# A change to a kernel

A Trainium2 kernel in Tile. Each change is traced through the code before it is run; then its result is given, and at the end why.

## The inputs

From the reference program:

~~~python
kernel_name = 'mk_conv_seq_d2_conv_nchw64_1c07f4'
~~~

The reference program's inputs, by name, type and shape:

~~~text
x: float32 [8, 64, 128, 128]
L0_conv_row_in_w: float32 [256, 64]
L0_conv_row_conv_w: float32 [128, 1, 4]
L0_conv_row_conv_b: float32 [128]
L0_conv_row_xp_w: float32 [36, 128]
L0_conv_row_dt_w: float32 [128, 4]
L0_conv_row_dt_b: float32 [128]
L0_conv_row_A_log: float32 [128, 16]
L0_conv_row_D: float32 [128]
L0_conv_row_out_w: float32 [64, 128]
L0_conv_col_in_w: float32 [256, 64]
L0_conv_col_conv_w: float32 [128, 1, 4]
L0_conv_col_conv_b: float32 [128]
L0_conv_col_xp_w: float32 [36, 128]
L0_conv_col_dt_w: float32 [128, 4]
L0_conv_col_dt_b: float32 [128]
L0_conv_col_A_log: float32 [128, 16]
L0_conv_col_D: float32 [128]
L0_conv_col_out_w: float32 [64, 128]
L0_conv_gn_w: float32 [64]
L0_conv_gn_b: float32 [64]
L1_conv_origin_weight: float32 [73728]
L1_conv_P_weight: float32 [40, 73728]
L1_conv_new_param: float32 [40]
L1_conv_bn1_gamma: float32 [64]
L1_conv_bn1_beta: float32 [64]
L1_conv_bn2_gamma: float32 [64]
L1_conv_bn2_beta: float32 [64]
~~~

## The kernel

This version passes the check below.

~~~python
from contextlib import ExitStack
import numpy as np
import concourse.bass as bass
import concourse.tile as tile
from concourse import mybir
from concourse._compat import with_exitstack
F32 = mybir.dt.float32
AF = mybir.ActivationFunctionType
ALU = mybir.AluOpType
PSUM = bass.MemoryType.PSUM
DRAM = bass.MemoryType.DRAM
P = 128
C = 64
W = 128
HH = W // 2
N = 512
SEQ = N // W
NCH = W // SEQ
NS = 16
NQ = 4
NG = 4
NTAP = 4
EPS = 1e-5
LAG = 4
GPS = (2, 5, 9, 12, 15)
@with_exitstack
def tile_mamba2d_then_resblock(ctx: ExitStack, tc: tile.TileContext, x, par, gn, p_w, o_w, new_p, bn, cst, out):
    nc = tc.nc
    B = x.shape[0]
    FREE = HH * W
    NT = FREE // N
    const = ctx.enter_context(tc.tile_pool(name="const", bufs=1))
    dram = ctx.enter_context(tc.tile_pool(name="dram", bufs=1, space=DRAM))
    x1_d = dram.tile([B, P, FREE], F32, name="x1_d")
    c1_d = dram.tile([B, P, FREE], F32, name="c1_d")
    c2_d = dram.tile([B, P, FREE], F32, name="c2_d")
    w2_d = dram.tile([P, 2, 3, P], F32, name="w2_d")
    st1_d = dram.tile([P, B, NT, 6], F32, name="st1_d")
    def load(shape, src, name):
        t = const.tile(shape, F32, name=name)
        nc.sync.dma_start(out=t, in_=src)
        return t
    gmat = load([P, P], cst["gmat"], "gmat")
    gnw = load([P, 1], gn[0], "gnw")
    gnb = load([P, 1], gn[1], "gnb")
    bnp = [load([P, 1], v, f"bn{i}") for i, v in enumerate(bn)]
    w1 = const.tile([P, 2, 3, P], F32, name="w1")
    fold = const.tile([P, 32], F32, name="fold")
    wt = []
    with tc.tile_pool(name="prep", bufs=2) as prep, tc.tile_pool(name="prep_ps", bufs=2, space=PSUM) as prep_ps:
        ident = prep.tile([P, P], F32, name="ident", bufs=1)
        nc.sync.dma_start(out=ident, in_=cst["ident"])
        iv = ident.rearrange("p (c n) -> p n c", n=4)
        nc.vector.tensor_add(fold, iv[:, 0, :], iv[:, 1, :])
        nc.vector.tensor_add(fold, fold, iv[:, 2, :])
        nc.vector.tensor_add(fold, fold, iv[:, 3, :])
        for o, p in enumerate(par):
            inw = prep.tile([P, 2 * P], F32, name="inw")
            for hf in range(2):
                nc.sync.dma_start(out=inw[hf * C : (hf + 1) * C, :], in_=p["in_wT"])
            cw = prep.tile([P, NTAP, P], F32, name="cw")
            nc.scalar.dma_start(out=cw, in_=p["conv_wT"].partition_broadcast(P))
            wc = const.tile([P, 2, NTAP, P], F32, name=f"wc{o}")
            wz = const.tile([P, 2, P], F32, name=f"wz{o}")
            nc.vector.memset(wc, 0.0)
            nc.vector.memset(wz, 0.0)
            for hf in range(2):
                h = slice(hf * C, (hf + 1) * C)
                for j in range(NTAP):
                    nc.vector.tensor_mul(wc[h, hf, j, :], inw[h, 0:P], cw[h, j, :])
                nc.vector.tensor_copy(wz[h, hf, :], inw[h, P : 2 * P])
            xpr = prep.tile([4, P], F32, name="xpr")
            nc.sync.dma_start(out=xpr, in_=p["xp_w"][0:4, :])
            dtw = prep.tile([4, P], F32, name="dtw")
            nc.sync.dma_start(out=dtw, in_=p["dt_wT"])
            wd_ps = prep_ps.tile([P, P], F32, name="wd_ps")
            nc.tensor.matmul(wd_ps, xpr, dtw, start=True, stop=True)
            wd = const.tile([P, P], F32, name=f"wd{o}")
            nc.vector.tensor_copy(wd, wd_ps)
            xpT = const.tile([P, 4 + 2 * NS], F32, name=f"xpT{o}")
            nc.scalar.dma_start(out=xpT, in_=p["xp_wT"])
            wb = const.tile([P, NG, 32, 4], F32, name=f"wb{o}")
            for g in range(NG):
                nc.vector.tensor_copy(
                    wb[:, g], xpT[:, 4 + 4 * g : 8 + 4 * g].unsqueeze(1).to_broadcast([P, 32, 4])
                )
            A = const.tile([P, NQ, NG], F32, name=f"A{o}")
            av = p["A_log"].rearrange("(q c) (g n) -> q g c n", c=32, n=4)
            with nc.allow_non_contiguous_dma(reason="a few hundred elements, once"):
                for q in range(NQ):
                    for g in range(NG):
                        nc.scalar.dma_start(out=A[:, q, g : g + 1], in_=av[q, g].unsqueeze(2))
            nc.scalar.activation(A, A, AF.Exp)
            nc.vector.tensor_scalar(A, A, -1.0, None, ALU.mult)
            owT = prep.tile([P, C], F32, name="owT")
            nc.scalar.dma_start(out=owT, in_=p["out_wT"])
            wo = const.tile([P, 2, C], F32, name=f"wo{o}")
            for hf in range(2):
                nc.vector.tensor_scalar(wo[:, hf, :], owT, 0.25, None, ALU.mult)
            dcol = prep.tile([P, 1], F32, name="dcol")
            nc.sync.dma_start(out=dcol, in_=p["D"])
            dg = const.tile([P, P], F32, name=f"dg{o}")
            nc.vector.tensor_scalar(dg, ident, dcol, None, ALU.mult)
            wt.append(
                dict(
                    wc=wc, wz=wz, wd=wd, wb=wb.rearrange("p g c n -> p (g c n)"), wbc=xpT[:, 4:], A=A, wo=wo,
                    conv_b=load([P, 1], p["conv_b"], f"conv_b{o}"),
                    dt_b=load([P, 1], p["dt_b"], f"dt_b{o}"),
                    dg=dg,
                )
            )
        NPAR = p_w.shape[0]
        npb = prep.tile([P, NPAR], F32, name="npb", bufs=1)
        nc.sync.dma_start(out=npb, in_=new_p.partition_broadcast(P))
        osc = prep.tile([P, 1], F32, name="osc", bufs=1)
        nc.vector.memset(osc, 1.0)
        nc.vector.tensor_copy(osc[C:P, :], npb[C:P, NPAR - 1 : NPAR])
        wacc = prep.tile([P, 9, C], F32, name="wacc", bufs=1)
        wflat = wacc.rearrange("p k c -> p (k c)")
        nc.scalar.dma_start(out=wflat, in_=o_w)
        nc.vector.tensor_scalar(wflat, wflat, osc, None, ALU.mult)
        PB = 8
        for i0 in range(0, NPAR, PB):
            pt = prep.tile([P, PB, 9 * C], F32, name="pt")
            nc.sync.dma_start(out=pt, in_=p_w[i0 : i0 + PB].rearrange("i p f -> p i f"))
            for i in range(PB):
                nc.vector.scalar_tensor_tensor(
                    wflat, pt[:, i, :], npb[:, i0 + i : i0 + i + 1], wflat, ALU.mult, ALU.add
                )
        w2s = prep.tile([P, 2, 3, P], F32, name="w2s", bufs=1)
        for k, w in enumerate((w1, w2s)):
            nc.vector.memset(w, 0.0)
            for blk in range(2):
                for e in range(2):
                    for m in range(2):
                        kh = 2 * blk - e - m + 1
                        if 0 <= kh < 3:
                            nc.sync.dma_start(
                                out=w[e * C : (e + 1) * C, blk, :, m * C : (m + 1) * C],
                                in_=wacc[k * C : (k + 1) * C, 3 * kh : 3 * kh + 3, :],
                            )
        nc.sync.dma_start(out=w2_d, in_=w2s)
    def pooled(small, ps, mv, mat, tag):
        mean_ps, var_ps = ps
        nc.tensor.matmul(mean_ps, mat, mv[:, 0:1], start=True, stop=True)
        mean = small.tile([P, 1], F32, name=f"m_{tag}", tag="mean")
        nc.vector.tensor_copy(mean, mean_ps)
        dev = small.tile([P, 1], F32, name=f"d_{tag}", tag="dev")
        nc.vector.tensor_sub(dev, mv[:, 0:1], mean)
        v = small.tile([P, 1], F32, name=f"v_{tag}", tag="v")
        nc.vector.scalar_tensor_tensor(v, dev, dev, mv[:, 1:2], ALU.mult, ALU.add)
        nc.tensor.matmul(var_ps, mat, v, start=True, stop=True)
        ve = small.tile([P, 1], F32, name=f"ve_{tag}", tag="ve")
        nc.vector.tensor_scalar(ve, var_ps, EPS, None, ALU.add)
        sq = small.tile([P, 1], F32, name=f"sq_{tag}", tag="sq")
        nc.scalar.activation(sq, ve, AF.Sqrt)
        r = small.tile([P, 1], F32, name=f"r_{tag}", tag="r")
        nc.vector.reciprocal(r, sq)
        t = small.tile([P, 1], F32, name=f"t_{tag}", tag="t")
        nc.vector.tensor_mul(t, r, r)
        nc.vector.tensor_mul(t, t, ve)
        nc.vector.tensor_scalar(t, t, -0.5, 1.5, ALU.mult, ALU.add)
        nc.vector.tensor_mul(r, r, t)
        return mean, r
    def affine(small, mean, r, w, b, tag):
        s = small.tile([P, 1], F32, name=f"s_{tag}", tag="s")
        nc.vector.tensor_mul(s, r, w)
        t = small.tile([P, 1], F32, name=f"b_{tag}", tag="b")
        nc.vector.tensor_mul(t, mean, s)
        nc.vector.tensor_sub(t, b, t)
        return s, t
    with ExitStack() as st:
        big = st.enter_context(tc.tile_pool(name="big", bufs=1))
        rep = st.enter_context(tc.tile_pool(name="rep", bufs=2))
        unit = st.enter_context(tc.tile_pool(name="unit", bufs=8))
        work = st.enter_context(tc.tile_pool(name="work", bufs=2))
        small = st.enter_context(tc.tile_pool(name="small", bufs=2))
        scratch = st.enter_context(tc.tile_pool(name="scratch", bufs=2, space=DRAM))
        psa = st.enter_context(tc.tile_pool(name="psa", bufs=1, space=PSUM))
        psm = st.enter_context(tc.tile_pool(name="psm", bufs=1, space=PSUM))
        xt = big.tile([P, HH, W], F32, name="xt")
        xp = big.tile([P, HH, W], F32, name="xp")
        strips = []
        for k in range(2):
            strip = big.tile([P, SEQ + 1, W + 2], F32, name=f"strip{k}")
            nc.vector.memset(strip, 0.0)
            strips.append(strip)
        zeros = big.tile([P, 2, SEQ], F32, name="zeros")
        nc.vector.memset(zeros, 0.0)
        def load_image(b):
            xb = x[b].rearrange("p (h w) -> p h w", w=W)
            RB = HH // 8
            for k in range(8):
                nc.sync.dma_start(out=xt[:, k * RB : (k + 1) * RB, :], in_=xb[:, k * RB : (k + 1) * RB, :])
        def project(ps, lhsT, g, s, start, stop):
            ps = ps.rearrange("p (q t) -> p q t", t=W)
            if g["o"] == 0:
                hf, r = divmod(SEQ * g["i"], HH)
                lo, hi = max(s, 0), W + min(s, 0)
                nc.tensor.matmul(
                    ps[:, :, lo:hi], lhsT[hf], xt[:, r : r + SEQ, lo - s : hi - s], start=start, stop=stop
                )
                return
            for hf in range(2):
                lo, hi = max(hf * HH + s, 0), min((hf + 1) * HH + s, W)
                nc.tensor.matmul(
                    ps[:, :, lo:hi], lhsT[hf], g["xc"][:, :, lo - s - hf * HH : hi - s - hf * HH],
                    start=start and hf == 0, stop=stop and hf == 1, skip_group_check=True,
                )
        def prepare(g, before):
            w = wt[g["o"]]
            if g["o"] == 1:
                g["xc"] = work.tile([P, SEQ, HH], F32, name="xc", bufs=1)
                i = SEQ * g["i"]
                nc.scalar.copy(g["xc"], xt.rearrange("p h w -> p w h")[:, i : i + SEQ, :])
            yield
            cp = psm.tile([P, 2, N], F32, name="cp", tag="pt")
            for d in range(2):
                for s in range(NTAP):
                    j = NTAP - 1 - s
                    project(
                        cp[:, d, :], [w["wc"][:, 0, j, :], w["wc"][:, 1, j, :]], g,
                        s if d == 0 else -s, s == 0, s == NTAP - 1,
                    )
                    if s % 2:
                        yield
            u = work.tile([P, 2, N], F32, name="u")
            nc.scalar.activation(u, cp, AF.Silu, bias=w["conv_b"])
            if before is not None:
                nc.scalar.activation(before["sz"], before["sz"], AF.Silu)
            g["u"] = u
            yield
            dp = psm.tile([P, 2, N], F32, name="dp", tag="pt")
            for d in range(2):
                nc.tensor.matmul(dp[:, d, :], w["wd"], u[:, d, :], start=True, stop=True)
            yield
            nc.scalar.activation(dp, dp, AF.Softplus, bias=w["dt_b"])
            yield
            dd = g["dd"] = scratch.tile([2, 2, 32, NQ, N], F32, name="dd")
            def keep(k, v):
                for q in range(NQ):
                    nc.sync.dma_start(
                        out=dd[k, :, :, q, :].rearrange("d c t -> c d t"), in_=v[32 * q : 32 * (q + 1)]
                    )
            du = work.tile([P, 2, N], F32, name="du", tag="nat")
            nc.vector.tensor_mul(du, dp, u)
            dl = work.tile([P, 2, N], F32, name="dl", tag="nat")
            nc.scalar.copy(dl, dp)
            keep(1, du)
            keep(0, dl)
            yield
            bp = psm.tile([P, 2, N], F32, name="bp", tag="pt")
            for d in range(2):
                nc.tensor.matmul(bp[0 : 2 * NS, d, :], w["wbc"], u[:, d, :], start=True, stop=True)
            replicate(g, 0, 0)
            yield
            bc = work.tile([2 * NS, 2, N], F32, name="bc", tag="nat")
            nc.scalar.copy(bc, bp[0 : 2 * NS])
            bd = scratch.tile([2 * NS, 2, N], F32, name="bd")
            nc.sync.dma_start(out=bd, in_=bc)
            g["bd"] = bd
            replicate(g, 1, 0)
            yield
            replicate(g, 0, 1)
            yield
            zp = psa.tile([P, N], F32, name="zp", tag="b")
            project(zp, [w["wz"][:, 0, :], w["wz"][:, 1, :]], g, 0, True, True)
            g["sz"] = work.tile([P, N], F32, name="sz")
            nc.scalar.copy(g["sz"], zp)
            replicate(g, 1, 1)
            yield
        def replicate(g, half, d):
            for k, what in enumerate(("dl", "du")):
                t = rep.tile([P, 2, N], F32, name=what, bufs=5)
                src = g["dd"][k, d, :, 2 * half : 2 * half + 2, :].rearrange("c q t -> c (q t)")
                nc.sync.dma_start(
                    out=t.rearrange("p q t -> p (q t)"), in_=src.unsqueeze(1).to_broadcast([32, 4, 2 * N])
                )
                g[what, half, d] = t
        def where(r):
            ng, k = divmod(r, 4)
            return k % 2, ng, k // 2
        def c_rows(g, ng):
            t = rep.tile([P, 2, N], F32, name="c", bufs=2)
            src = g["bd"][NS + 4 * ng : NS + 4 * ng + 4].rearrange("n d t -> n (d t)")
            nc.sync.dma_start(out=t.rearrange("p d t -> p (d t)"), in_=src.partition_broadcast(32))
            g["c", ng] = t
        def b_tile(g, r):
            half, ng, d = where(r)
            t = rep.tile([P, N], F32, name="bt", bufs=3)
            nc.sync.dma_start(out=t, in_=g["bd"][4 * ng : 4 * ng + 4, d, :].partition_broadcast(32))
            g["bt", r] = t
        def b_rows(g, r):
            half, ng, d = where(r)
            pb = psa.tile([P, N], F32, name="pb", tag="b")
            nc.tensor.matmul(pb, wt[g["o"]]["wb"][:, P * ng : P * (ng + 1)], g["u"][:, d, :], start=True, stop=True)
            g["pb"] = pb
        def decay(g, r):
            half, ng, d = where(r)
            dA = g["dA", r] = psa.tile([P, 2, SEQ, W], F32, name=f"dA{half}")
            t, edge = (slice(1, W), 0) if d == 0 else (slice(0, W - 1), W - 1)
            nc.scalar.copy(dA[:, :, :, edge], zeros)
            dl = g["dl", half, d].rearrange("p q (s t) -> p q s t", t=W)
            for j in range(2):
                nc.scalar.activation(
                    dA[:, j, :, t], dl[:, j, :, t], AF.Exp, scale=wt[g["o"]]["A"][:, 2 * half + j, ng : ng + 1]
                )
        def drive(g, r):
            half, ng, d = where(r)
            s = unit.tile([P, 2, N], F32, name="s")
            engine, b = (nc.gpsimd, g.pop(("bt", r))) if r in GPS else (nc.vector, g["pb"])
            engine.tensor_mul(s, g["du", half, d], b.unsqueeze(1).to_broadcast([P, 2, N]))
            g["s", r] = s
        def scan(g, r):
            half, ng, d = where(r)
            a = g.pop(("dA", r)).rearrange("p j s t -> p (j s t)")
            s = g["s", r].rearrange("p j t -> p (j t)")
            if d == 0:
                nc.vector.tensor_tensor_scan(s, a, s, 0.0, ALU.mult, ALU.add)
            else:
                nc.vector.tensor_tensor_scan(s[:, ::-1], a[:, ::-1], s[:, ::-1], 0.0, ALU.mult, ALU.add)
        def weigh(g, r):
            half, ng, d = where(r)
            s, c = g["s", r], g["c", ng][:, d, :]
            nc.gpsimd.tensor_mul(s, s, c.unsqueeze(1).to_broadcast([P, 2, N]))
        def skip(g):
            g["yp"] = psa.tile([P, N], F32, name="yp")
            for d in range(2):
                nc.tensor.matmul(
                    g["yp"], wt[g["o"]]["dg"], g["u"][:, d, :], start=d == 0, stop=False, skip_group_check=True
                )
        def add_up(g, r):
            for half in range(2):
                s = g.pop(("s", r + half))
                for j in range(2):
                    q = 2 * half + j
                    nc.tensor.matmul(
                        g["yp"][32 * q : 32 * (q + 1), :], fold, s[:, j, :], start=False, stop=r == UN - 2,
                        skip_group_check=True,
                    )
        def gate(g):
            g["y"] = work.tile([P, N], F32, name="y", tag="tok", bufs=3)
            nc.vector.tensor_mul(g["y"], g["yp"], g["sz"])
        def emit(g):
            o, i, w = g["o"], g["i"], wt[g["o"]]
            op = psm.tile([P, 2, N], F32, name="op", tag="pt")[:, 0, :]
            nc.tensor.matmul(op, w["wo"].rearrange("p h c -> p (h c)"), g["y"], start=True, stop=True)
            yield
            o3 = op.rearrange("p (q t) -> p q t", t=W)
            if o == 0:
                hf, r = divmod(SEQ * i, HH)
                hs = slice(hf * C, (hf + 1) * C)
                nc.scalar.copy(xp[hs, r : r + SEQ, :], o3[hs])
            else:
                for hf in range(2):
                    hs = slice(hf * C, (hf + 1) * C)
                    v = xp[hs, :, SEQ * i : SEQ * (i + 1)].rearrange("p h w -> p w h")
                    nc.vector.tensor_add(v, o3[hs, :, hf * HH : (hf + 1) * HH], v)
                if i == 0:
                    stats[g["b"]] = small.tile([P, NCH, 6], F32, name="gst", bufs=1)
                nc.vector.bn_stats(stats[g["b"]][:, i, :], xp[:, :, SEQ * i : SEQ * (i + 1)])
            yield
        def normalize(b, stt):
            xf = xp.rearrange("p h w -> p (h w)")
            mv = small.tile([P, 2], F32, name="gmv")
            nc.vector.bn_aggr(mv, stt)
            ps = psm.tile([P, 2, N], F32, name="gps", tag="pt")
            mean, r = pooled(small, [ps[:, j, 0:1] for j in range(2)], mv, gmat, "gn")
            s, t = affine(small, mean, r, gnw, gnb, "gn")
            yield
            for k in range(NT):
                c = slice(N * k, N * (k + 1))
                nc.scalar.activation(xf[:, c], xf[:, c], AF.Silu, bias=t, scale=s)
                xr = work.tile([P, N], F32, name="xr", tag="tok", bufs=3)
                nc.sync.dma_start(out=xr, in_=x[b][:, c])
                yield
                nc.gpsimd.tensor_add(xr, xr, xf[:, c])
                nc.sync.dma_start(out=x1_d[b][:, c], in_=xr)
                yield
        def strip_of(b, t, k):
            x1 = x1_d[b].rearrange("p (h w) -> p h w", w=W)
            strip = strips[k % 2]
            for e in range(2):
                es = slice(e * C, (e + 1) * C)
                rows = [2 * SEQ * t + 2 * j - e for j in range(SEQ + 1)]
                for hf in range(2):
                    js = [j for j, r in enumerate(rows) if hf * HH <= r < (hf + 1) * HH]
                    if js:
                        r = rows[js[0]] - hf * HH
                        nc.sync.dma_start(
                            out=strip[es, js[0] : js[-1] + 1, 1 : W + 1],
                            in_=x1[hf * C : (hf + 1) * C, r : r + 2 * len(js) - 1 : 2, :],
                        )
                if rows[0] < 0:
                    nc.vector.memset(strip[es, 0, :], 0.0)
                if rows[-1] >= W:
                    nc.vector.memset(strip[es, SEQ, :], 0.0)
        def conv1(b):
            order = [0, 1, 9, 2, 10, 3, 11, 4, 12, 5, 13, 6, 14, 7, 15, 8]
            strip_of(b, order[0], 0)
            st1 = small.tile([P, NT, 6], F32, name="st1", bufs=1)
            yield
            for k, t in enumerate(order):
                if k + 1 < NT:
                    strip_of(b, order[k + 1], k + 1)
                ps = psm.tile([P, 2, N], F32, name="cps", tag="pt")[:, 0, :]
                for kw in range(3):
                    for blk in range(2):
                        nc.tensor.matmul(
                            ps.rearrange("p (r w) -> p r w", w=W), w1[:, blk, kw, :],
                            strips[k % 2][:, blk : blk + SEQ, kw : kw + W],
                            start=(kw == 0 and blk == 0), stop=(kw == 2 and blk == 1),
                        )
                    yield
                cs = work.tile([P, N], F32, name="cs", tag="tok", bufs=3)
                nc.scalar.copy(cs, ps)
                nc.sync.dma_start(out=c1_d[b][:, t * N : (t + 1) * N], in_=cs)
                yield
                nc.vector.bn_stats(st1[:, t, :], cs)
                if k == NT - 1:
                    nc.sync.dma_start(out=st1_d[:, b], in_=st1)
                yield
        UN = 4 * NG
        PER = 2 * NCH
        PREP = (0, 1, 2, 3, 4, 5, 6, 8, 9, 10, 11, 12, 13)
        OUT = 12
        NORM = (5, 7)
        CONV = (14, 15, 0, 1, 2)
        gs = [dict(b=b, o=o, i=i) for b in range(B) for o in range(2) for i in range(NCH)]
        total = UN * len(gs)
        stats = {}
        pieces, norm, conv3, output = (iter(()) for _ in range(4))
        def at(s):
            return gs[s // UN], s % UN
        def fetch(s):
            if s < total and s % UN in GPS:
                b_tile(*at(s))
        def fetch_c(s):
            if s < total and s % 4 == 0:
                g, r = at(s)
                c_rows(g, where(r)[1])
        def ahead(r):
            return 2 if r == GPS[0] else 3
        with tc.manual_schedule():
            load_image(0)
            for _ in prepare(gs[0], None):
                pass
            fetch_c(0)
            fetch_c(4)
            for s in range(7):
                fetch(s)
            decay(*at(0))
            b_rows(*at(0))
            drive(*at(0))
            for s in range(total + UN):
                n, r = divmod(s, UN)
                live = n < len(gs)
                prev = gs[n - 1] if n else None
                if r == 0:
                    for _ in pieces:
                        pass
                    pieces = prepare(gs[n + 1], gs[n]) if n + 1 < len(gs) else iter(())
                if s + 1 < total:
                    decay(*at(s + 1))
                    if (s + 1) % UN not in GPS:
                        drive(*at(s + 1))
                for k in (2, 3):
                    if s + k < total and (s + k) % UN in GPS and ahead((s + k) % UN) == k:
                        drive(*at(s + k))
                if live:
                    scan(*at(s))
                    weigh(*at(s))
                if r == LAG - 1 and prev:
                    gate(prev)
                if s == total - 1:
                    nc.scalar.activation(gs[n]["sz"], gs[n]["sz"], AF.Silu)
                if s % 2 == 0 and s + 2 < total:
                    b_rows(*at(s + 2))
                if r in CONV and n % PER > 5 or r >= CONV[0] and n % PER == 5:
                    next(conv3, None)
                if r in PREP:
                    next(pieces, None)
                if r == LAG and live:
                    skip(gs[n])
                if s % 2 == 0 and LAG <= s < total + LAG:
                    add_up(*at(s - LAG))
                if r in NORM and n % PER:
                    next(norm, None)
                fetch(s + 7)
                fetch_c(s + 3)
                if r == OUT and prev:
                    if n % PER == 5:
                        next(conv3, None)
                    output = emit(prev)
                    next(output)
                elif r == OUT + 1:
                    next(output, None)
                    if n % PER == 0 and prev:
                        for _ in conv3:
                            pass
                        norm = normalize(prev["b"], stats.pop(prev["b"]))
                        next(norm)
                        conv3 = conv1(prev["b"])
                elif r == 8 and live and n % PER == PER - 2 and gs[n]["b"] + 1 < B:
                    load_image(gs[n]["b"] + 1)
            for _ in range(2 * 5):
                next(norm)
            next(conv3)
            for _ in range(NT):
                for _ in range(2):
                    next(norm, None)
                for _ in range(5):
                    next(conv3)
    with ExitStack() as st:
        big = st.enter_context(tc.tile_pool(name="big2", bufs=1))
        stage = st.enter_context(tc.tile_pool(name="stage", bufs=3))
        small = st.enter_context(tc.tile_pool(name="small2", bufs=1))
        psm = st.enter_context(tc.tile_pool(name="psm2", bufs=1, space=PSUM))
        psw = st.enter_context(tc.tile_pool(name="psw2", bufs=3, space=PSUM))
        w2 = big.tile([P, 2, 3, P], F32, name="w2")
        nc.sync.dma_start(out=w2, in_=w2_d)
        bmat = small.tile([P, P], F32, name="bmat")
        nc.sync.dma_start(out=bmat, in_=cst["bmat"])
        st1 = small.tile([P, B, NT, 6], F32, name="st1")
        nc.sync.dma_start(out=st1, in_=st1_d)
        mv = small.tile([P, 2], F32, name="mv1")
        nc.vector.bn_aggr(mv, st1.rearrange("p b t s -> p (b t s)"))
        pps = psm.tile([P, 4], F32, name="pps")
        mean, r = pooled(small, [pps[:, 0:1], pps[:, 1:2]], mv, bmat, "bn1")
        s, t = affine(small, mean, r, bnp[0], bnp[1], "bn1")
        xps = []
        for k in range(2):
            xp = big.tile([P, HH + 1, W + 2], F32, name=f"xp{k}")
            nc.vector.memset(xp, 0.0)
            xps.append(xp)
        st2 = small.tile([P, B, NT, 6], F32, name="st2")
        RB = HH // 4
        for b in range(B):
            xp = xps[b % 2]
            cb = c1_d[b].rearrange("p (h w) -> p h w", w=W)
            for k in range(0, HH + 1, RB):
                ct = stage.tile([P, RB, W], F32, name="ct")
                for e in range(2):
                    es = slice(e * C, (e + 1) * C)
                    lo, hi = max(k, e), min(k + RB, HH + e)
                    if lo < hi:
                        nc.scalar.dma_start(out=ct[es, lo - k : hi - k, :], in_=cb[es, lo - e : hi - e, :])
                        if k == 0 or k == HH:
                            nc.scalar.activation(
                                xp[es, lo:hi, 1 : W + 1], ct[es, lo - k : hi - k, :], AF.Relu, bias=t[es], scale=s[es]
                            )
                if 0 < k < HH:
                    nc.scalar.activation(xp[:, k : k + RB, 1 : W + 1], ct, AF.Relu, bias=t, scale=s)
            c2v = c2_d[b].rearrange("(v c) (j e w) -> v c j e w", c=C, e=2, w=W)
            for k in range(0, NT, 2):
                ps = psw.tile([P, 2, N], F32, name="cps")
                for j in range(2):
                    for kw in range(3):
                        for blk in range(2):
                            r = SEQ * (k + j) + blk
                            nc.tensor.matmul(
                                ps[:, j, :].rearrange("p (r w) -> p r w", w=W), w2[:, blk, kw, :],
                                xp[:, r : r + SEQ, kw : kw + W],
                                start=(kw == 0 and blk == 0), stop=(kw == 2 and blk == 1),
                            )
                    nc.vector.bn_stats(st2[:, b, k + j, :], ps[:, j, :])
                cs = stage.tile([P, 2 * N], F32, name="cs")
                nc.scalar.copy(cs, ps.rearrange("p j n -> p (j n)"))
                hf, j0 = divmod(SEQ * k, HH // 2)
                for e in range(2):
                    nc.sync.dma_start(
                        out=c2v[hf, :, j0 : j0 + 2 * SEQ, e, :],
                        in_=cs[e * C : (e + 1) * C].rearrange("p (j w) -> p j w", w=W),
                    )
        mv2 = small.tile([P, 2], F32, name="mv2")
        nc.vector.bn_aggr(mv2, st2.rearrange("p b t s -> p (b t s)"))
        mean, r = pooled(small, [pps[:, 2:3], pps[:, 3:4]], mv2, bmat, "bn2")
        s, t = affine(small, mean, r, bnp[2], bnp[3], "bn2")
        CH = 2048
        for b in range(B):
            for k in range(0, FREE, CH):
                cc = stage.tile([P, CH], F32, name="cc")
                nc.sync.dma_start(out=cc, in_=c2_d[b, :, k : k + CH])
                xx = stage.tile([P, CH], F32, name="xx")
                nc.scalar.dma_start(out=xx, in_=x1_d[b, :, k : k + CH])
                nc.vector.scalar_tensor_tensor(cc, cc, s, xx, ALU.mult, ALU.add)
                nc.scalar.activation(cc, cc, AF.Relu, bias=t)
                nc.gpsimd.dma_start(out=out[b, :, k : k + CH], in_=cc)
def _constants():
    p = np.arange(P)
    sel = np.zeros((4, 2 * NS, 2 * NS), np.float32)
    sel[[0, 2, 3]] = np.eye(2 * NS)
    c = p % C
    gmat = np.where(c[:, None] // 16 == c[None, :] // 16, 1.0 / 32, 0.0).astype(np.float32)
    bmat = np.where(c[:, None] == c[None, :], 0.5, 0.0).astype(np.float32)
    return {"sel": sel.reshape(P, 2 * NS), "ident": np.eye(P, dtype=np.float32), "gmat": gmat, "bmat": bmat}
def kernel(**inputs):
    import concourse.bacc as bacc
    from concourse.bass_utils import run_bass_kernel_spmd as run
    inputs = {k: np.asarray(v) for k, v in inputs.items()}
    nc = bacc.Bacc("TRN2", target_bir_lowering=False, num_devices=1)
    arrays = {}
    def give(name, a):
        a = np.ascontiguousarray(a)
        arrays[name] = a
        return nc.dram_tensor(name, a.shape, mybir.dt.from_np(a.dtype), kind="ExternalInput").ap()
    def twice(v):
        return np.concatenate([v, v]).reshape(P, 1)
    x = inputs["x"]
    B = x.shape[0]
    xh = give("x_h", x.reshape(B, C, 2, HH, W).transpose(0, 2, 1, 3, 4).reshape(B, P, HH * W))
    par = []
    for o in ("row", "col"):
        g = {k: inputs[f"L0_conv_{o}_{k}"] for k in ("in_w", "conv_w", "conv_b", "xp_w", "dt_w", "dt_b", "A_log", "D", "out_w")}
        laid = {
            "in_wT": g["in_w"].T,
            "conv_wT": g["conv_w"][:, 0, :].T,
            "conv_b": g["conv_b"].reshape(P, 1),
            "xp_w": g["xp_w"],
            "xp_wT": g["xp_w"].T,
            "dt_wT": g["dt_w"].T,
            "dt_b": g["dt_b"].reshape(P, 1),
            "A_log": g["A_log"],
            "D": g["D"].reshape(P, 1),
            "out_wT": g["out_w"].T,
        }
        par.append({k: give(f"{o}_{k}", v) for k, v in laid.items()})
    gn = [give(f"gn_{k}", twice(inputs[f"L0_conv_gn_{k}"])) for k in ("w", "b")]
    pw = inputs["L1_conv_P_weight"]
    p_w = give("p_w", pw.reshape(-1, 2, C, C, 9).transpose(0, 1, 3, 4, 2).reshape(-1, P, 9 * C))
    o_w = give("o_w", inputs["L1_conv_origin_weight"].reshape(2, C, C, 9).transpose(0, 2, 3, 1).reshape(P, 9 * C))
    new_p = give("new_p", inputs["L1_conv_new_param"])
    bn = [give(f"{k}", twice(inputs[f"L1_conv_{k}"])) for k in ("bn1_gamma", "bn1_beta", "bn2_gamma", "bn2_beta")]
    cst = {k: give(f"cst_{k}", v) for k, v in _constants().items()}
    out = nc.dram_tensor("out_0", (B, P, HH * W), F32, kind="ExternalOutput").ap()
    with tile.TileContext(nc) as tc:
        tile_mamba2d_then_resblock(tc, xh, par, gn, p_w, o_w, new_p, bn, cst, out)
    r = run(nc, [arrays], core_ids=[0])
    got = r.results[0]["out_0"]
    return np.ascontiguousarray(got.reshape(B, 2, C, HH, W).transpose(0, 2, 1, 3, 4).reshape(B, C, W, W))
~~~

## The check

Each version is built for the chip and then run in the instruction-level simulator with its race detector on. The run must end, and the outputs must be finite and agree with the reference within bounds. A version can fail by a data race, a semaphore race, a deadlock, NaN or inf, wrong values, a read of memory that it has not written, or a refusal by the build. The simulator fills memory that was never written with NaN and refuses most reads of bytes that still belong to an earlier tile. Tile gives a tile its slot at its first write; tiles of one tag take their slots in the order in which the code first writes them, while other ready work may be reordered; a deadlock over slots is found when the kernel is built. The race detector takes semaphore waits and drains, with what follows from them, as order. Queue order serves between TensorE's matmuls and transposes, except in the row-tile case below; on another engine it does not order a compute instruction's write after an earlier compute instruction's read, whatever the distance. It also counts as data races, when nothing orders them, two engines on one PSUM bank and 32-partition quadrant, reads included; two matmuls from different row tiles of one tiling mode into one bank and quadrant; and two Pool instructions in which different Q7 cores both read or both write the same 16 partitions, the cores being counted from each operand's start partition. A wait on an engine's compute instruction covers its earlier compute instructions. Most reads of SBUF or PSUM bytes last written under another tensor's name are refused, padding included.

## Change 1, to the kernel above

~~~diff
--- before.py
+++ after.py
@@ -257,7 +257,7 @@
             bc = work.tile([2 * NS, 2, N], F32, name="bc", tag="nat")
             nc.scalar.copy(bc, bp[0 : 2 * NS])
             bd = scratch.tile([2 * NS, 2, N], F32, name="bd")
-            nc.sync.dma_start(out=bd, in_=bc)
+            nc.scalar.dma_start(out=bd, in_=bc)
             g["bd"] = bd
             replicate(g, 1, 0)
             yield
@@ -280,11 +280,12 @@
         def where(r):
             ng, k = divmod(r, 4)
             return k % 2, ng, k // 2
-        def c_rows(g, ng):
-            t = rep.tile([P, 2, N], F32, name="c", bufs=2)
-            src = g["bd"][NS + 4 * ng : NS + 4 * ng + 4].rearrange("n d t -> n (d t)")
-            nc.sync.dma_start(out=t.rearrange("p d t -> p (d t)"), in_=src.partition_broadcast(32))
-            g["c", ng] = t
+        def c_rows(g, r):
+            half, ng, d = where(r)
+            t = rep.tile([P, N], F32, name="c", bufs=5)
+            src = g["bd"][NS + 4 * ng : NS + 4 * ng + 4, d, :]
+            nc.sync.dma_start(out=t, in_=src.partition_broadcast(32))
+            g["c", ng, d] = t
         def b_tile(g, r):
             half, ng, d = where(r)
             t = rep.tile([P, N], F32, name="bt", bufs=3)
@@ -321,7 +322,7 @@
                 nc.vector.tensor_tensor_scan(s[:, ::-1], a[:, ::-1], s[:, ::-1], 0.0, ALU.mult, ALU.add)
         def weigh(g, r):
             half, ng, d = where(r)
-            s, c = g["s", r], g["c", ng][:, d, :]
+            s, c = g["s", r], g["c", ng, d]
             nc.gpsimd.tensor_mul(s, s, c.unsqueeze(1).to_broadcast([P, 2, N]))
         def skip(g):
             g["yp"] = psa.tile([P, N], F32, name="yp")
@@ -398,11 +399,10 @@
         def conv1(b):
             order = [0, 1, 9, 2, 10, 3, 11, 4, 12, 5, 13, 6, 14, 7, 15, 8]
             strip_of(b, order[0], 0)
+            strip_of(b, order[1], 1)
             st1 = small.tile([P, NT, 6], F32, name="st1", bufs=1)
             yield
             for k, t in enumerate(order):
-                if k + 1 < NT:
-                    strip_of(b, order[k + 1], k + 1)
                 ps = psm.tile([P, 2, N], F32, name="cps", tag="pt")[:, 0, :]
                 for kw in range(3):
                     for blk in range(2):
@@ -417,6 +417,8 @@
                 nc.sync.dma_start(out=c1_d[b][:, t * N : (t + 1) * N], in_=cs)
                 yield
                 nc.vector.bn_stats(st1[:, t, :], cs)
+                if k + 2 < NT:
+                    strip_of(b, order[k + 2], k + 2)
                 if k == NT - 1:
                     nc.sync.dma_start(out=st1_d[:, b], in_=st1)
                 yield
@@ -433,21 +435,19 @@
         def at(s):
             return gs[s // UN], s % UN
         def fetch(s):
-            if s < total and s % UN in GPS:
-                b_tile(*at(s))
-        def fetch_c(s):
-            if s < total and s % 4 == 0:
-                g, r = at(s)
-                c_rows(g, where(r)[1])
+            for k in range(8):
+                r = (s + k) % UN
+                if s + k < total and r in GPS and k == (6 if r == GPS[0] else 4 if r == GPS[1] else 7):
+                    b_tile(*at(s + k))
+                if s + k < total and r % 2 == 0 and k == (4 if r < 4 else 5):
+                    c_rows(*at(s + k))
         def ahead(r):
             return 2 if r == GPS[0] else 3
         with tc.manual_schedule():
             load_image(0)
             for _ in prepare(gs[0], None):
                 pass
-            fetch_c(0)
-            fetch_c(4)
-            for s in range(7):
+            for s in range(-6, 0):
                 fetch(s)
             decay(*at(0))
             b_rows(*at(0))
@@ -476,7 +476,7 @@
                     nc.scalar.activation(gs[n]["sz"], gs[n]["sz"], AF.Silu)
                 if s % 2 == 0 and s + 2 < total:
                     b_rows(*at(s + 2))
-                if r in CONV and n % PER > 5 or r >= CONV[0] and n % PER == 5:
+                if r in CONV and n % PER > 6 or r >= CONV[0] and n % PER == 6:
                     next(conv3, None)
                 if r in PREP:
                     next(pieces, None)
@@ -486,10 +486,9 @@
                     add_up(*at(s - LAG))
                 if r in NORM and n % PER:
                     next(norm, None)
-                fetch(s + 7)
-                fetch_c(s + 3)
+                fetch(s)
                 if r == OUT and prev:
-                    if n % PER == 5:
+                    if n % PER == 6:
                         next(conv3, None)
                     output = emit(prev)
                     next(output)
~~~

### Trace

1. Hunks in order.
- H1: the store of `bc` into DRAM tile `bd` moves from the sync queue to the scalar queue.
- H2: `c_rows` takes a unit `r` and loads one direction: tile `c` is [P, N], `bufs=5`, key `("c", ng, d)`.
- H3: `weigh` reads `g["c", ng, d]`.
- H4, H5: `conv1` loads strips 0 and 1 at its head; the strip for `k + 2` is loaded at the end of tile k.
- H6: `fetch(s)` now issues `b_tile` 6, 4 or 7 steps ahead and `c_rows` 4 or 5 ahead; the prologue is `range(-6, 0)`.
- H7, H8: `conv3` starts at `n % PER == 6` instead of 5; `fetch(s)` replaces both old calls.

2. H1. Tiles and dtypes are unchanged, with no cast. The Trainium skill, DMA: Bandwidth & Descriptors, states that a plain DMA from ACT is HWDGE like one from SP. It also warns that a shared queue does not order two DMAs, so the readers of `bd` need the completion semaphore on either queue, and Tile derives that from tile `bd`. The neighbour before it on ACT is `nc.scalar.copy(bc, bp[0 : 2 * NS])`, a tracked read-after-write on `bc`. Neither instruction waits for a slot that later ACT work frees: the `nat` slot is taken by the copy.

3. Keys and shapes. `where` gives half = k % 2, d = k // 2, so units r and r+1 (r even) share (ng, d). `c_rows` runs for even r: 8 tiles per group, each read by two `weigh` calls. The source `bd[NS+4ng : NS+4ng+4, d, :]` is [4, N], broadcast 32 times to 128 partitions, rows 16..31 of 32. It holds the values of the old `[:, d, :]` slice. Space per partition: old 2 × 4096 = 8192 bytes, new 5 × 2048 = 10240, growth 2048 bytes; the SBUF total is not formed here.

4. Does `g["bd"]` exist when the next group is fetched? Pieces of `prepare`: 1 xc, 2-5 taps, 6 u, 7 dp, 8 Softplus, 9 dd, 10 bp, 11 bd. PREP maps them to r = 0..6, 8, 9, 10, 11, so `bd` is written at r = 11, above `fetch(s)` in the loop body.
- `c_rows`: unit 0 at r = 12, unit 2 at 14, unit 4 at 15; units 6, 8, 10, 12, 14 at own r = 1, 3, 5, 7, 9.
- `b_tile`: unit 2 at r = 12 of the group before; unit 5 at own r = 1, 9 at 2, 12 at 5, 15 at 8.
The earliest read is r = 12, one step after the store. The last reader of `bd` of n−1 is `c_rows` at r = 9 of group n−1, long past.

5. Prologue. Unit u is fetched at s = u − k. Negative values: b 2 at −4; c 0 at −4, c 2 at −2, c 4 at −1. All lie in −6..−1. Can a negative `s + k` reach `at`? `s + k` in −6..−1 gives r = 10..15, whose k is 5 or 7. s = −6, k = 5 gives −1, r = 15: c needs an even r, b needs k = 7. No call results. Unit 5 has k = 4 (s = 1) and unit 6 has s = 1, both in the loop. At the end `s + k < total` stops the fetches.

6. Is each `bt` loaded before `drive` pops it? Drive times: unit 2 at r = 0, 5 at 2, 9 at 6, 12 at 9, 15 at 12. Fetch times: −4, 1, 2, 5, 8. Each fetch comes first; unit 5 has one step of margin. Slots, `bufs=3`: bt5 (r = 1) takes the slot of the earlier bt12, driven at r = 9 before; bt9 (2) that of bt15, driven at 12; bt12 (5) that of bt2, driven at 0; bt15 (8) that of bt5, driven at 2; next bt2 (12) that of bt9, driven at 6. Every freeing reader precedes the new write in program order.

7. `c` slots, `bufs=5`, reuse five loads back. c6 at r = 1 takes old c12, last read by `weigh` at 13. c8 at 3 takes old c14 (15). c10 at 5 takes c0 (1). c12 at 7 takes c2 (3). c14 at 9 takes c4 (5). Next c0 at 12 takes c6 (7), c2 at 14 takes c8 (9), c4 at 15 takes c10 (11). No load waits on a later reader, so no slot cycle forms.

8. Strips. Tile k reads `strips[k % 2]`; `strip_of(..., k + 2)` rewrites that strip after tile k's six matmuls in program order, a write-after-read that Tile tracks. Tiles 0, 1 come from the head, 2..15 from k = 0..13. Edge memsets stay inside `strip_of`.

9. Are the `x1_d` rows stored before a strip reads them? Tile t needs image rows 8t−1..8t+8. Norm chunk k holds local rows 4k..4k+3 of both halves, stored at call 2k+2. Needs in order: t=0: chunk 2; 1: 4; 9: 4; 2: 6; 10: 6; 3: 8; 11: 8; 4: 10; 12: 12−2 = 10 (rows 95..104, local 40); 5, 13: 12; 6, 14: 14; 7, 15, 8: 15.
Steady state: two calls per group from n % PER = 1, at r = 5, 7, so chunk k is stored in group k+1. The head runs at group 6, r = 12, with chunks 0..5 stored and 4 needed. Tile k runs from r = 14 of group 6+k; its fifth piece is r = 2 of group 7+k, with chunks 0..5+k stored. It loads order[k+2]: k=0 needs 4 of 5; k=1 needs 6 of 6; k=2 6 of 7; k=3 8 of 8; k=5 10 of 10; k=7 12 of 12; k=9 14 of 14; k=11 15 of 15. Odd k is exactly met, never short.

10. The tail after the loop, last image. `range(2 * 5)` stores chunks 0..4; the head needs 2 and 4, met. Trip k makes two norm calls, storing chunk 5+k, then five conv pieces ending in the load of order[k+2]. These are the counts of step 9: k=1 needs 6 and has 6, k=9 needs 14 and has 14, k=10 stores 15 before t=7 is loaded at k=11. Conv pieces: 1 + 16 × 5 = 81 yields, matching 81 `next(conv3)` calls.

11. Tag `pt` and `tok`. The `cps` pieces stay at r = 14, 15, 0, 1, 2 and only shift by one group; the copy at r = 1 comes before `next(pieces)` writes `cp`. Tiles run in groups 6..22, within PER = 64. The head at r = 12 writes no PSUM. `cs` is read by `bn_stats` one step after its copy, before `gate` at r = 3 takes another `tok` slot.

12. Weighing. No certain fault was found. The riskiest new access is the strip load of order[k+2] at odd k, which has zero margin; it is closed by the move to `n % PER == 6` and, in the tail, by `for _ in range(2): next(norm, None)` ahead of the conv pieces. The remaining risk is the 2048 extra SBUF bytes. The forecast is a pass.

Verdict before the run: it passes the check (chance of passing: 86 in 100).

### Result

The version passed the check. It also gave the right result on a Trainium2 chip.

## Why change 1 passed

A near version produced NaN or inf:

~~~text
NonfiniteError: x1_d_60 has 8192 nan elements, 20%
~~~

From that version to this one:

~~~diff
--- before.py
+++ after.py
@@ -477,5 +477,5 @@
                 if s % 2 == 0 and s + 2 < total:
                     b_rows(*at(s + 2))
-                if r in CONV and n % PER > 5 or r >= CONV[0] and n % PER == 5:
+                if r in CONV and n % PER > 6 or r >= CONV[0] and n % PER == 6:
                     next(conv3, None)
                 if r in PREP:
@@ -489,5 +489,5 @@
                 fetch(s)
                 if r == OUT and prev:
-                    if n % PER == 5:
+                    if n % PER == 6:
                         next(conv3, None)
                     output = emit(prev)
~~~

The weak place was the earlier prefetch of strips in `conv1`. The head now runs `strip_of(b, order[1], 1)`, and tile k ends with `strip_of(b, order[k + 2], k + 2)`. The rule comes from the code: a strip may read `x1_d` rows only after `normalize` has stored them. Its `nc.sync.dma_start(out=x1_d[b][:, c], in_=xr)` stores one chunk of 4 local rows per group, chunk k at r = 7 of group k+1.

With `n % PER == 5` the head runs at r = 12 of group 5, with chunks 0..4 stored. It needs chunks 2 and 4 and is safe. Tile k ends at r = 2 of group 6+k, with chunks 0..4+k stored. At k = 1 it loads t = 2, image rows 15..24, and row 24 lies in chunk 6, which is not yet stored. The message does not name the load; this one is likely. Its odd load, rows 15..23, ends in chunk 5 and is clean. Its even load, rows 16..24, reads 64 × 5 × 128 = 40960 elements and has row 24 unwritten: 64 × 128 = 8192 NaN, 20% of 40960, as in the message.

With `n % PER == 6` chunks 0..5+k are stored, so k = 1 finds chunk 6. The old kernel kept 5 because it loaded only `order[k + 1]`, at the start of tile k.

The trace in hindsight. Step 9 decided it: chunks 0..5+k stored against the need of `order[k + 2]`, met exactly at k = 1, 3, 5, 7, 9. One phrase there holds only as a count of chunks: "Odd k is exactly met". At k = 11 chunks stop at 15 and t = 7 needs 15, but chunk 15 is stored two groups before that load. Step 12's "zero margin" holds only for odd k from 1 to 9 and is false for k = 11 and 13. The entry "12: 12−2 = 10" has the right value, since local row 40 is in chunk 10. The SBUF total was left unformed in step 3; the build accepting the kernel settles that the extra 2048 bytes fit.

To carry over. When a prefetch in a hand-interleaved schedule is moved earlier, tabulate for each trip the last chunk that the load needs against the last chunk that the producer has stored by that step, in both the steady loop and the tail.
